# A change to a kernel

A Trainium2 kernel in raw Bass. Each change is traced through the code before it is run; then its result is given, and at the end why.

## The inputs

The reference program's inputs, by name, type and shape:

~~~text
x: float32 [64, 768]
src: int32 [2048]
dst: int32 [2048]
edge_attr_256: float32 [2048, 256]
edge_attr_32: float32 [2048, 32]
node_type_6: int32 [64]
L0_gnn_Wn: float32 [768, 768]
L0_gnn_bn: float32 [768]
L0_gnn_We: float32 [768, 256]
L0_gnn_be: float32 [768]
L0_gnn_W1: float32 [3, 768, 1536]
L0_gnn_b1: float32 [3, 768]
L0_gnn_ln_g: float32 [3, 768]
L0_gnn_ln_b: float32 [3, 768]
L0_gnn_W2: float32 [3, 768, 768]
L0_gnn_b2: float32 [3, 768]
L0_gnn_Wqkv: float32 [2304, 768]
L0_gnn_bqkv: float32 [2304]
L0_gnn_Wo: float32 [768, 768]
L0_gnn_bo: float32 [768]
L0_ffn_slots: float32 [64, 768]
L0_ffn_scale: float32 [64]
L0_ffn_fc1_weight: float32 [64, 768, 48]
L0_ffn_fc1_bias: float32 [64, 48]
L0_ffn_fc2_weight: float32 [64, 48, 768]
L0_ffn_fc2_bias: float32 [64, 768]
L0_ffn_norm_weight: float32 [768]
L1_gnn_W_type: float32 [6, 768, 768]
L1_gnn_b_type: float32 [6, 768]
L1_gnn_msg_W1: float32 [1536, 768]
L1_gnn_msg_b1: float32 [768]
L1_gnn_msg_W2: float32 [768, 768]
L1_gnn_msg_b2: float32 [768]
L1_gnn_edge_W1: float32 [32, 192]
L1_gnn_edge_b1: float32 [192]
L1_gnn_edge_W2: float32 [192, 1]
L1_gnn_edge_b2: float32 [1]
L1_gnn_agg_W1: float32 [768, 768]
L1_gnn_agg_b1: float32 [768]
L1_gnn_agg_W2: float32 [768, 768]
L1_gnn_agg_b2: float32 [768]
L1_gnn_out_W: float32 [768, 768]
L1_gnn_out_b: float32 [768]
L1_gnn_ln_g: float32 [768]
L1_gnn_ln_b: float32 [768]
L1_ffn_enc_w: float32 [768, 64]
L1_ffn_enc_b: float32 [64]
L1_ffn_sw_w: float32 [64, 8]
L1_ffn_sw_b: float32 [8]
L1_ffn_w1: float32 [8, 768, 64]
L1_ffn_b1: float32 [8, 64]
L1_ffn_w2: float32 [8, 64, 768]
L1_ffn_b2: float32 [8, 768]
~~~

## The kernel

This version passes the check below. Parts that the changes do not touch are left out, as marked.

~~~python
import concourse.bass as bass
from concourse import mybir
from contextlib import ExitStack
N = 64
E = 2048
D = 768
HALF = D // 2
P = 128
NI = D // P
NJ = NI // 2
L = 3
DE = 256
DA = 32
H4 = D // 4
HEADS = 8
DH = D // HEADS
HJ = HEADS // 2
F = 48
TYPES = 6
R = 64
X = 8
TE = E // P
NB = N * F // D
SB = N // 32
Q = D // 4
SLOT = 3 * D
RING = 13
EPS = 1e-5
ROW_BE, ROW_BN, ROW_B1, ROW_B2, ROW_BQKV, ROW_BO, ROW_FC1 = 0, 1, 2, 5, 8, 11, 12
ROW_TYPE, ROW_MSG1, ROW_AGG1, ROW_AGG2, ROW_OUT, ROW_FFN1, ROW_EDGE1 = 16, 22, 23, 24, 25, 26, 27
ROW_NORM, ROW_LNG, ROW_LNB, ROW_EDGE2 = 28, 29, 30, 31
ROW_MSG2, ROW_FFN2, ROW_FC2 = 32, 33, 64
C_G, C_B, C_ENCB, C_SCALE = 0, L * NI, 2 * L * NI, 2 * L * NI + 1
COL_PACK = 2 * L * NI + 2
def chunk(i):
    return 3 * (i % 2) + i // 2
def load_order():
    order = [("ef", 0), ("ef", 1), ("We", 0), ("Wn", 0), ("Wn", 1)]
    for l in range(L):
        order += [(f"W1a{l}", 0), (f"W1a{l}", 1), (f"W1b{l}", 0), (f"W1b{l}", 1), (f"W2{l}", 0), (f"W2{l}", 1)]
    order += [(f"W{c}", k) for c in "qkvo" for k in range(2)]
    order += [(f"fc1{b}", k) for b in range(NB) for k in range(2)]
    order += [(f"fc2{b}", k) for b in range(NB) for k in range(2)]
    order += [(f"Wt{t}", k) for t in range(TYPES) for k in range(2)]
    order += [("Wm", k) for k in range(4)]
    order += [(w, k) for w in ("Wm2", "Wg1", "Wg2", "Wout", "w1", "w2") for k in range(2)]
    return order
def part_width(name):
    return {"ef": TE // 2 * DE, "We": 2 * D, "w1": 3 * X * R, "w2": 2 * D}.get(name, SLOT)
LOADS = load_order()
LOAD = {part: k for k, part in enumerate(LOADS)}
COMBINES = ["x0", "slots", "l0", "l1", "l2", "f0", "tok", "g1", "go", "f1"]
POWERS = ["x0", "slots", "l0", "l1", "l2", "f0", "tok", "g1", "go", "f1"]
TURNS = ["x0", "edges", "slots", "l0", "l1", "l2", "nodes", "attn", "tok", "xn1", "h", "x3"]
CHAIN = ["Wm2", "Wg1", "Wg2", "Wout"]
LEFT = 2 * P
GATES = [2, 4, 6, 8]
CONSTS = ["ident", "mix", "iota", "blocks", "small", "pair", "fills", "slotmask", "probs"]
def build(nc, ins, out):
    fp32, bf16, i32, f32r = mybir.dt.float32, mybir.dt.bfloat16, mybir.dt.int32, mybir.dt.float32r
    ALU, ACT, AX = mybir.AluOpType, mybir.ActivationFunctionType, mybir.AxisListType
    ctx = ExitStack()
    with ctx:
        def sb(name, shape, dt=fp32):
            return ctx.enter_context(nc.sbuf_tensor(name, shape, dt))
        def bank(name):
            return ctx.enter_context(nc.psum_tensor(name, [P, 512], fp32))
        def sem(name):
            return ctx.enter_context(nc.semaphore(name))
        ring = sb("ring", [P, RING, SLOT])
        bias = sb("bias", [P, D])
# ... lines 72 to 80 left out
        keep = sb("keep", [P, HALF])
        hrow = sb("hrow", [P, HALF])
        tmp = sb("tmp", [P, HALF])
        cols = sb("cols", [P, NI, N])
        cols2 = sb("cols2", [P, NI, N])
# ... lines 86 to 102 left out
        ramp = sb("ramp", [P, X])
# ... lines 104 to 110 left out
        routesel = sb("routesel", [P, N])
        ident = sb("ident", [P, P])
# ... lines 113 to 125 left out
        small = sb("small", [P, 8])
# ... lines 127 to 133 left out
        encw = sb("encw", [P, NI, R])
        sww = sb("sww", [R, X])
# ... lines 136 to 154 left out
        dispatch_w = sb("dispatch_w", [P, P])
        soft = sb("soft", [P, N])
        soft2 = sb("soft2", [P, 1 + SB, P])
        mx = sb("mx", [P, HJ])
        ssum = sb("ssum", [P, HJ])
        rsum = sb("rsum", [P, HJ])
        enc_t = sb("enc_t", [R, 2, N])
        lg = sb("lg", [P, X])
        pe_ = sb("pe_", [P, X])
        pr = sb("pr", [P, X])
        cand = sb("cand", [P, X])
        route = sb("route", [P, X])
        route4 = sb("route4", [P, X // 2])
        route_pad = sb("route_pad", [N, P])
        T = [bank(f"T{k}") for k in range(3)]
        ACC = [bank(f"ACC{k}") for k in range(4)]
        SM = bank("SM")
        chain_acc = [(ACC[1], ACC[3]), (ACC[2], T[2])]
        arrived = [sem(f"arrived{k}") for k in range(RING)]
        ring_used = sem("ring_used")
        x_in, idx_in, type_in, bias_in, col_in, tail_in = (sem(n) for n in ("x_in", "idx_in", "type_in", "bias_in", "col_in", "tail_in"))
        ew1_clear = sem("ew1_clear")
        rows_made, rows_kept = sem("rows_made"), sem("rows_kept")
        slots_in, ea_in, ew1_in, encw_in, sww_in = (sem(n) for n in ("slots_in", "ea_in", "ew1_in", "encw_in", "sww_in"))
        out_done = sem("out_done")
        consts_made, pool_link = sem("consts_made"), sem("pool_link")
        dve_link, act_link = sem("dve_link"), sem("act_link")
        stats_ready, combined, power_asked, power_done = sem("stats_ready"), sem("combined"), sem("power_asked"), sem("power_done")
        rows_ready, turned_a, turned_b, cols_a, cols_b = sem("rows_ready"), sem("turned_a"), sem("turned_b"), sem("cols_a"), sem("cols_b")
        onehots, onehot_copy, sums_made, spread_ready = sem("onehots"), sem("onehot_copy"), sem("sums_made"), sem("spread_ready")
        edges_made, edges_kept = sem("edges_made"), sem("edges_kept")
        nodes_ready, comb_made, comb_ready = sem("nodes_ready"), sem("comb_made"), sem("comb_ready")
        gate_made, gate_relu, gate_mult, gate_red = sem("gate_made"), sem("gate_relu"), sem("gate_mult"), sem("gate_red")
        gate_asked, gate_exp, gate_ready, gsum_made, gsum_ready = sem("gate_asked"), sem("gate_exp"), sem("gate_ready"), sem("gsum_made"), sem("gsum_ready")
        q_row, k_row, v_row, heads_turned, q_cols, k_cols = (sem(n) for n in ("q_row", "k_row", "v_row", "heads_turned", "q_cols", "k_cols"))
        scores_made, scores_shift, probs_made, probs_turned = sem("scores_made"), sem("scores_shift"), sem("probs_made"), sem("probs_turned")
# ... lines 191 to 193 left out
        hid_made, hid_turned, hid_masked, y_ready, mix_out = sem("hid_made"), sem("hid_turned"), sem("hid_masked"), sem("y_ready"), sem("mix_out")
        typed_ready, typesel_ready = sem("typed_ready"), sem("typesel_ready")
        pair_turned, pq_left, pq_round, pq_rest = (sem(n) for n in ("pair_turned", "pq_left", "pq_round", "pq_rest"))
        tail_bias = sem("tail_bias")
        left_made, left_ready, left_turned, left_cols = (sem(n) for n in ("left_made", "left_ready", "left_turned", "left_cols"))
        right_ready, right_turned, right_cols = (sem(n) for n in ("right_ready", "right_turned", "right_cols"))
        pair_ready, gathered_left, gathered_right, msg_act, msg_dve, scattered = sem("pair_ready"), sem("gathered_left"), sem("gathered_right"), sem("msg_act"), sem("msg_dve"), sem("scattered")
        enc_made, enc_ready, route_made, route_max, route_exp = sem("enc_made"), sem("enc_ready"), sem("route_made"), sem("route_max"), sem("route_exp")
        route_ready, route_turned, routesel_ready = sem("route_ready"), sem("route_turned"), sem("routesel_ready")
        gelu_made, exp_turned, exp_cols, final_ready = sem("gelu_made"), sem("exp_turned"), sem("exp_cols"), sem("final_ready")
        def used(name, part=1):
            return LOAD[name, part] + 1
        def slot(name, part):
            k = LOAD[name, part]
            return ring[:, k % RING, 0:part_width(name)]
        def at(names, name):
            return names.index(name) + 1
        def halves(ap, n=HALF):
            return [(h, ap[h * N:(h + 1) * N, 0:n]) for h in range(2)]
        block = ctx.enter_context(nc.Block())
        @block.sync
        def _(sp):
            sp.dma_start(x0[:, :], ins["x"]).then_inc(x_in, 16)
            for k, (name, part) in enumerate(LOADS):
                if k >= RING:
                    sp.wait_ge(ring_used, k - RING + 1)
                src = ins[name]
                w = part_width(name)
                sp.dma_start(slot(name, part), src[:, part * w:(part + 1) * w]).then_inc(arrived[k % RING], 16)
            sp.wait_ge(final_ready, 1)
            sp.dma_start(out, row[:, :]).then_inc(out_done, 16)
            sp.wait_ge(out_done, 16)
        @block.gpsimd
        def _(pool):
            links = [0]
            def link(op):
                links[0] += 1
                op.then_inc(pool_link, 1)
                pool.wait_ge(pool_link, links[0])
            made = [0]
            def done(op):
                made[0] += 1
                op.then_inc(consts_made, 1)
                pool.wait_ge(consts_made, made[0])
            def diagonal(ap, base, pattern, fill):
                return nc.gpsimd.affine_select(out=ap, in_=ap, pattern=pattern, compare_op=ALU.not_equal, fill=fill,
                                               base=base, channel_multiplier=1)
# ... lines 241 to 255 left out
            def power(name):
                k = POWERS.index(name)
                pool.wait_ge(power_asked, k + 1)
                nc.gpsimd.tensor_tensor(pout[:, k:k + 1], pin[:, k:k + 1], nhalf[:, :], ALU.pow).then_inc(power_done, 1)
# ... lines 260 to 280 left out
            def gate_products(first, last):
                for u in range(first, last):
                    pool.wait_ge(gate_relu, u + 1)
                    if u >= 2:
                        pool.wait_ge(gate_red, u - 1)
                    nc.gpsimd.tensor_tensor(eprod[:, u % 2, :], ehid[:, u % 2, :], rows4[:, 3, :], ALU.mult).then_inc(gate_mult, 1)
            pool.wait_ge(rows_kept, 1)
            gate_products(0, GATES[0])
# ... lines 289 to 296 left out
        def _(pe):
            def mm(o, lhsT, rhs, start=True, stop=True):
                return nc.tensor.matmul(o, lhsT, rhs, start=start, stop=stop)
            def ready(name, part):
                k = LOAD[name, part]
                pe.wait_ge(arrived[k % RING], 16 * (k // RING + 1))
            def combine(name, sums=False):
                k = COMBINES.index(name)
                pe.wait_ge(stats_ready, k + 1)
                last = mm(SM[:, 0:2], mean2[:, :], mv[:, k, :])
                if not sums:
                    last = mm(SM[:, 2:3], diff2[:, :], mv[:, k, 0:1])
                last.then_inc(combined, 1)
            def turn(name, src):
                pe.wait_ge(rows_ready, at(TURNS, name))
                for j in range(NJ):
                    o = T[j // 2][:, (j % 2) * P:(j % 2 + 1) * P]
                    last = nc.tensor.transpose(o, src[:, j * P:(j + 1) * P], ident[:, :])
                    if j == 1:
                        last.then_inc(turned_a, 1)
                last.then_inc(turned_b, 1)
            def pick(k, n=N):
                return ident[:, k:k + 1].to_broadcast([P, n])
            def add_bias(acc, k, stat=None, width=HALF, end=False):
                for h in range(2):
                    last = mm(acc[h * N:(h + 1) * N, 0:width], pick(k) if stat is None else stat,
                              bias[:, h * width:(h + 1) * width], True, end)
                return last
            def product(acc, stationary, name, turn_name=None, first=False, end=True, width=HALF, per=3, n=NI):
                for i in range(n):
                    if turn_name and i == 0:
                        pe.wait_ge(cols_a, at(TURNS, turn_name))
                    if turn_name and i == 4:
                        pe.wait_ge(cols_b, at(TURNS, turn_name))
                    if i % per == 0:
                        ready(name, i // per)
                    w = slot(name, i // per).rearrange("p (i c) -> p i c", i=per)
                    for h in range(2):
                        last = mm(acc[h * N:(h + 1) * N, 0:width], stationary(i),
                                  w[:, i % per, h * width:(h + 1) * width], first and i == 0, end and i == n - 1)
                    if i % per == per - 1:
                        last.then_inc(ring_used, 1)
            def chunks(t):
                return lambda i: t[:, i, :]
# ... lines 341 to 393 left out
            def gate_hidden(first, last):
                for u in range(first, last):
                    acc = ACC[2 + u % 2]
                    if u >= 2:
                        pe.wait_ge(gate_relu, u - 1)
                    mm(acc[:, 0:2 * H4], pick(ROW_EDGE1, P), bias[:, 0:2 * H4], True, False)
                    mm(acc[:, 0:2 * H4], ea[:, u // 2, :], ew1[:, (u % 2) * 2 * H4:(u % 2 + 1) * 2 * H4], False, True)\
                        .then_inc(gate_made, 1)
# ... lines 402 to 455 left out
            for k in range(2):
                add_bias(ACC[3 * (1 - k)], ROW_NORM + k, end=True).then_inc(rows_made, 1)
            combine("f0")
            pe.wait_ge(rows_kept, 2)
            add_bias(ACC[3], ROW_NORM + 2, end=True).then_inc(rows_made, 1)
            combine("tok", sums=True)
            turn("tok", row)
# ... lines 463 to 482 left out
            def fc1(b):
# ... lines 484 to 488 left out
                for i in range(NI):
# ... lines 490 to 495 left out
                    if i % 3 == 2:
                        last.then_inc(ring_used, 1)
            def turn_hidden(k):
                pe.wait_ge(hid_made, 2 * k + 2)
                for j in range(NJ):
                    last = nc.tensor.transpose(T[1 + k][:, j * P:(j + 1) * P], hid[:, k, j * P:(j + 1) * P], ident[:, :])
                last.then_inc(hid_turned, 1)
# ... lines 503 to 508 left out
            for k in range(SB):
# ... lines 510 to 514 left out
                for g in range(4):
# ... lines 516 to 518 left out
                    for j in range(NJ):
                        for c in range(4):
                            last = mm(ACC[k][32 * c:32 * c + 32, 0:Q], hid_t[:, k, j, 32 * g:32 * g + 32],
                                      w[:, j, c * Q:(c + 1) * Q], False, g == 3 and j == NJ - 1)
                    last.then_inc(ring_used, 1)
                    if k == 0 and g == 0:
                        turn_hidden(1)
# ... lines 526 to 537 left out
                product(ACC[0], lambda i: typed[:, t, i, :], f"Wt{t}", end=t == TYPES - 1)
            add_bias(T[2], ROW_AGG2, end=True)
            add_bias(ACC[3], ROW_OUT, end=True).then_inc(tail_bias, 1)
            for f in range(2):
                mm(ACC[1 + f][N:P, 0:HALF], pick(ROW_MSG1), bias[:, f * HALF:(f + 1) * HALF], True, False)
            turn("h", hrow)
            pe.wait_ge(cols_a, at(TURNS, "h"))
            pe.wait_ge(cols_b, at(TURNS, "h"))
            def pq_product(k):
                ready("Wm", k)
                w = slot("Wm", k).rearrange("p (i a c) -> p i a c", i=3, a=2)
                f = k // 2
                for i in range(3 * (k % 2), 3 * (k % 2) + 3):
                    mm(ACC[1 + f][0:N, 0:HALF], cols[:, i, :], w[:, i % 3, 0, :], i == 0, i == NI - 1)
                    last = mm(ACC[1 + f][N:P, 0:HALF], cols[:, i, :], w[:, i % 3, 1, :], False, i == NI - 1)
                last.then_inc(ring_used, 1)
            banks = [(T[0], T[1]), (T[2], SM), (ACC[3], ACC[1])]
            def gather(t, f):
                if t >= 3:
                    pe.wait_ge((msg_act, msg_dve)[f], t - 2)
                for k in range(2):
                    if t == 0 and f == 1:
                        pe.wait_ge((pq_round, pq_rest)[k], 1)
                    last = mm(banks[t % 3][f][:, 0:HALF], pair[:, t * P:(t + 1) * P],
                              pq[:, k, f * HALF:(f + 1) * HALF], k == 0, k == 1)
                last.then_inc((gathered_left, gathered_right)[f], 1)
            def scatter(t):
                pe.wait_ge(msg_act, t + 1)
                pe.wait_ge(msg_dve, t + 1)
                for h in range(2):
                    last = mm(ACC[0][h * N:(h + 1) * N, 0:HALF], to_dst[:, t, :], msg[:, t % 3, h * HALF:(h + 1) * HALF],
                              t == 0, t == TE - 1)
                last.then_inc(scattered, 1)
            for k in range(3):
                pq_product(k)
            pe.wait_ge(pq_left, 1)
            gather(0, 0)
            gather(1, 0)
            pq_product(3)
            gather(0, 1)
            gather(1, 1)
            for t in range(TE):
                if t + 2 < TE:
                    gather(t + 2, 0)
                    gather(t + 2, 1)
                scatter(t)
            def turn_left(src):
                n = turns[0]
                pe.wait_ge(left_ready, n + 1)
                for j in range(2):
                    last = nc.tensor.transpose(T[0][:, j * P:(j + 1) * P], src[:, j * P:(j + 1) * P], ident[:, :])
                last.then_inc(left_turned, 1)
            def turn_right(src):
                n = turns[0]
                pe.wait_ge(right_ready, n + 1)
                nc.tensor.transpose(T[1][:, 0:P], src[:, LEFT:HALF], ident[:, :]).then_inc(right_turned, 1)
                turns[0] += 1
            turns = [0]
            pe.wait_ge(gsum_ready, 1)
            def chain_bias(n, stat):
                for side, (lo, hi) in enumerate(((0, LEFT), (LEFT, HALF))):
                    for h in range(2):
                        mm(chain_acc[n % 2][side][h * N:(h + 1) * N, 0:hi - lo], stat,
                           bias[:, h * HALF + lo:h * HALF + hi], True, False)
# ... lines 602 to 605 left out
            for n, name in enumerate(CHAIN):
                turned = (cols, cols2)[n % 2]
                for side, (lo, hi) in enumerate(((0, LEFT), (LEFT, HALF))):
                    for i in range(NI):
# ... lines 610 to 618 left out
                        for h in range(2):
                            last = mm(chain_acc[n % 2][side][h * N:(h + 1) * N, 0:hi - lo], turned[:, i, :],
                                      w[:, i % 3, h * HALF + lo:h * HALF + hi], n >= 2 and i == 0, i == NI - 1)
                        if side == 1 and i % 3 == 2:
                            last.then_inc(ring_used, 1)
                    if side == 0:
                        last.then_inc(left_made, 1)
                if n < len(CHAIN) - 1:
                    turn_right(row)
            add_bias(ACC[0], ROW_FFN1, width=4 * R)
            combine("go")
            combine("f1")
            turn("x3", row)
            pe.wait_ge(encw_in, 16)
            pe.wait_ge(cols_a, at(TURNS, "x3"))
            pe.wait_ge(cols_b, at(TURNS, "x3"))
            for i in range(NI):
                last = mm(ACC[3][0:R, 0:N], encw[:, i, :], cols[:, i, :], i == 0, i == NI - 1)
            last.then_inc(enc_made, 1)
            pe.wait_ge(enc_ready, 1)
            pe.wait_ge(sww_in, 16)
            mm(T[2][:, 0:X], enc_t[:, :, :], sww[:, :]).then_inc(route_made, 1)
            product(ACC[0], chunks(cols), "w1", width=4 * R)
            pe.wait_ge(route_ready, 1)
            nc.tensor.transpose(ACC[3][:, 0:N], route_pad[:, :], ident[0:N, 0:N]).then_inc(route_turned, 1)
            pe.wait_ge(routesel_ready, 1)
            add_bias(ACC[1], None, routesel[:, :])
            pe.wait_ge(gelu_made, 1)
            for j in range(2):
                last = nc.tensor.transpose(T[0][:, j * P:(j + 1) * P], tmp[:, j * P:(j + 1) * P], ident[:, :])
            last.then_inc(exp_turned, 1)
            pe.wait_ge(exp_cols, 1)
            product(ACC[1], chunks(cols), "w2", per=2, n=4)
        @block.vector
        def _(dve):
            v = nc.vector
            links = [0]
            def link(op):
                links[0] += 1
                op.then_inc(dve_link, 1)
                dve.wait_ge(dve_link, links[0])
            def statistics(name, src, eps, pieces=None):
                k = COMBINES.index(name)
                if pieces is None:
# ... lines 663 to 670 left out
                else:
                    link(v.tensor_tensor(sc[:, k, 0:3], SM[:, 0:3], eps[:, :], ALU.add))
            def moments(name, src, pieces=None):
                k = COMBINES.index(name)
                statistics(name, src, eps3, pieces)
                q = POWERS.index(name)
                v.scalar_tensor_tensor(out=pin[:, q:q + 1], in0=sc[:, k, 2:3], scalar=sc[:, k, 2:3], in1=sc[:, k, 1:2],
                                       op0=ALU.mult, op1=ALU.add).then_inc(power_asked, 1)
            def root(name):
                q = POWERS.index(name)
                dve.wait_ge(power_done, q + 1)
                return pout[:, q:q + 1]
            def normalise(dst, name, src):
                r = root(name)
                k = COMBINES.index(name)
                return v.tensor_scalar(dst, src, sc[:, k, 0:1], r, ALU.subtract, ALU.mult)
            def collect(name, dst=None):
                dve.wait_ge(turned_a, at(TURNS, name))
                v.tensor_copy(cols[:, 0:4, :] if dst is None else dst, T[0][:, 0:4 * N]).then_inc(cols_a, 1)
            def sums_root(name, src, squares, least):
                k, q = COMBINES.index(name), POWERS.index(name)
                link(v.tensor_tensor_reduce(out=squares, in0=src, in1=src, scale=1.0, scalar=0.0, op0=ALU.mult,
                                            op1=ALU.add, accum_out=mv[:, k, 0:1]))
                v.tensor_copy(mv[:, k, 1:2], mv[:, k, 0:1]).then_inc(stats_ready, 1)
                dve.wait_ge(combined, k + 1)
                v.tensor_scalar(pin[:, q:q + 1], SM[:, 0:1], 2.0, least, ALU.mult, ALU.max).then_inc(power_asked, 1)
            v.memset(ew1[:, :], 0.0).then_inc(ew1_clear, 1)
            dve.wait_ge(x_in, 16)
# ... lines 699 to 704 left out
            normalise(row[:, :], "x0", x0[:, :]).then_inc(rows_ready, 1)
            def onehot(o, c0):
                return v.tensor_tensor(o, idxf[:, c0:c0 + TE].unsqueeze(2).to_broadcast([P, TE, N]),
                                       irow[:, :].unsqueeze(1).to_broadcast([P, TE, N]), ALU.is_equal)
# ... lines 709 to 714 left out
            collect("x0")
            v.tensor_copy(ident_b[:, :], ident[:, :]).then_inc(onehots, 1)
            dve.wait_ge(consts_made, at(CONSTS, "blocks"))
            dve.wait_ge(sums_made, 1)
# ... lines 719 to 732 left out
            for k in range(2):
                dve.wait_ge(pair_turned, k + 1)
                v.tensor_copy(pair[:, k * E // 2:(k + 1) * E // 2], ACC[1 + k][:, :].bitcast(bf16)).then_inc(pair_ready, 1)
            dve.wait_ge(ring_used, used("Wn"))
            v.tensor_copy(nodes[:, :], ACC[0][:, 0:HALF]).then_inc(nodes_ready, 1)
            dve.wait_ge(cols_b, at(TURNS, "edges"))
            u = 0
            for l in range(L):
                for j in range(NJ):
                    dve.wait_ge(comb_made, NJ * l + j + 1)
                    v.tensor_tensor(comb[:, j, :, :], T[j][:, 0:4 * N].rearrange("p (q n) -> p q n", q=4),
                                    edges2[:, j, :, :], ALU.add).then_inc(comb_ready, 1)
                if l == 0:
                    dve.wait_ge(type_in, 16)
# ... lines 747 to 803 left out
            collect("attn")
            dve.wait_ge(ring_used, used("Wo"))
            link(v.tensor_tensor(x1[:, :], ACC[2][:, 0:HALF], x1[:, :], ALU.add))
            statistics("f0", x1[:, :], None)
            kf, cf = POWERS.index("f0"), COMBINES.index("f0")
            link(v.scalar_tensor_tensor(out=small[:, 0:1], in0=sc[:, cf, 2:3], scalar=sc[:, cf, 2:3], in1=sc[:, cf, 1:2],
                                        op0=ALU.mult, op1=ALU.add))
            v.tensor_scalar(pin[:, kf:kf + 1], small[:, 0:1], 1.0 + EPS, EPS * EPS, ALU.mult, ALU.add).then_inc(power_asked, 1)
            v.tensor_scalar(small[:, 1:2], small[:, 0:1], (1.0 + EPS) * EPS ** 2, EPS ** 4, ALU.mult, ALU.add)
            dve.wait_ge(rows_kept, 2)
# ... lines 814 to 816 left out
            v.tensor_scalar(keep[:, :], tmp[:, :], root("f0"), None, ALU.mult)
            v.tensor_scalar(row[:, :], tmp[:, :], root("tok"), None, ALU.mult).then_inc(rows_ready, 1)
            collect("tok")
            dve.wait_ge(logits_made, 1)
            v.tensor_reduce(small[:, 1:2], ACC[0][:, 0:N], AX.X, ALU.max, negate=True).then_inc(logits_max, 1)
            dve.wait_ge(soft_made, 1)
            link(v.reciprocal(small[:, 3:4], small[:, 2:3]))
# ... lines 824 to 834 left out
            dve.wait_ge(mixed_made, 1)
            v.tensor_copy(cols[:, 0:4, :], T[1][:, 0:4 * N].rearrange("p (i n) -> p i n", n=N)).then_inc(mixed_a, 1)
            dve.wait_ge(consts_made, at(CONSTS, "slotmask"))
            for k in range(SB):
                dve.wait_ge(hid_turned, k + 1)
                v.tensor_tensor(hid_t[:, k, :, :], T[1 + k][:, 0:HALF].rearrange("p (j n) -> p j n", j=NJ),
                                slotmask[:, :, :], ALU.mult).then_inc(hid_masked, 1)
            dve.wait_ge(mix_out, 1)
            v.tensor_tensor(x2[:, 0:Q], ACC[2][:, 0:Q], x1[:, 0:Q], ALU.add)
            link(v.tensor_tensor(x2[:, Q:HALF], ACC[3][:, 0:Q], x1[:, Q:HALF], ALU.add))
            moments("g1", x2[:, :])
            normalise(keep[:, :], "g1", x2[:, :]).then_inc(rows_ready, 1)
            collect("xn1")
            dve.wait_ge(cols_a, at(TURNS, "xn1"))
            dve.wait_ge(cols_b, at(TURNS, "xn1"))
            for t in range(TYPES):
                v.tensor_tensor(typed[:, t, :, :], cols[:, :, :], typemask[:, t, :].unsqueeze(1).to_broadcast([P, NI, N]),
                                ALU.mult).then_inc(typed_ready, 1)
            dve.wait_ge(ring_used, used(f"Wt{TYPES - 1}"))
            v.tensor_copy(hrow[:, :], ACC[0][:, 0:HALF]).then_inc(rows_ready, 1)
            collect("h")
            dve.wait_ge(tail_bias, 1)
# ... lines 857 to 859 left out
            link(v.tensor_tensor(x2[:, :], x2[:, :], rows4[:, 2, :], ALU.add))
            dve.wait_ge(ring_used, used("Wm", 1))
            link(v.tensor_copy(pq[:, 0, 0:HALF], ACC[1][:, 0:HALF]))
            v.tensor_tensor(pq[:, 1, 0:HALF], ACC[1][:, 0:HALF], pq[:, 0, 0:HALF].bitcast(fp32), ALU.subtract)\
# ... lines 864 to 874 left out
            def left_out(n):
                dve.wait_ge(left_turned, n + 1)
                v.tensor_copy((cols, cols2)[n % 2][:, 0:4, :], T[0][:, 0:LEFT]).then_inc(left_cols, 1)
            dve.wait_ge(scattered, TE)
            v.tensor_copy(row[:, 0:LEFT], ACC[0][:, 0:LEFT]).then_inc(left_ready, 1)
            left_out(0)
            for n, name in enumerate(CHAIN[:-1]):
                for side, cs in enumerate((slice(0, LEFT), slice(LEFT, HALF))):
# ... lines 883 to 885 left out
                    else:
                        dve.wait_ge(ring_used, used(name))
                    acc = chain_acc[n % 2][side][:, 0:cs.stop - cs.start]
                    if name == "Wm2":
                        op = v.tensor_copy(row[:, cs], acc)
                    elif name == "Wg1":
                        op = v.tensor_scalar(row[:, cs], acc, 0.0, None, ALU.max)
                    else:
                        op = v.tensor_tensor(row[:, cs], acc, hbias[:, cs], ALU.add)
                    op.then_inc(left_ready if side == 0 else right_ready, 1)
                    if side == 0:
                        left_out(n + 1)
            acc = chain_acc[(len(CHAIN) - 1) % 2]
            dve.wait_ge(left_made, len(CHAIN))
            link(v.tensor_tensor(tmp[:, 0:LEFT], acc[0][:, 0:LEFT], keep[:, 0:LEFT], ALU.add))
            v.bn_stats(stat6b[:, 0, :], tmp[:, 0:LEFT])
            dve.wait_ge(ring_used, used("Wout"))
            link(v.tensor_tensor(tmp[:, LEFT:HALF], acc[1][:, 0:HALF - LEFT], keep[:, LEFT:HALF], ALU.add))
            moments("go", tmp[:, LEFT:HALF], stat6b)
            ko = COMBINES.index("go")
            link(v.scalar_tensor_tensor(out=hrow[:, :], in0=tmp[:, :], scalar=sc[:, ko, 0:1], in1=rows4[:, 1, :],
                                        op0=ALU.subtract, op1=ALU.mult))
            link(v.scalar_tensor_tensor(out=x3[:, :], in0=hrow[:, :], scalar=root("go"), in1=x2[:, :],
                                        op0=ALU.mult, op1=ALU.add))
            moments("f1", x3[:, :])
            normalise(row[:, :], "f1", x3[:, :]).then_inc(rows_ready, 1)
            collect("x3")
            dve.wait_ge(enc_made, 1)
            v.tensor_scalar(enc_t[:, :, :], ACC[3][0:R, 0:N].unsqueeze(1).to_broadcast([R, 2, N]),
                            colp[0:R, C_ENCB:C_ENCB + 1], None, ALU.add).then_inc(enc_ready, 1)
            dve.wait_ge(route_made, 1)
            link(v.tensor_tensor(lg[:, :], T[2][:, 0:X], tail[:, 0:X], ALU.add))
            v.tensor_reduce(small[:, 4:5], lg[:, :], AX.X, ALU.max, negate=True).then_inc(route_max, 1)
            dve.wait_ge(route_exp, 1)
            link(v.reciprocal(small[:, 6:7], small[:, 5:6]))
            link(v.tensor_scalar(pr[:, :], pe_[:, :], small[:, 6:7], None, ALU.mult))
            link(v.tensor_reduce(small[:, 7:8], pr[:, :], AX.X, ALU.max))
            link(v.scalar_tensor_tensor(out=cand[:, :], in0=pr[:, :], scalar=small[:, 7:8], in1=ramp[:, :],
                                        op0=ALU.is_equal, op1=ALU.mult))
            link(v.tensor_reduce(mx[:, 0:1], cand[:, :], AX.X, ALU.max))
            link(v.tensor_scalar(route[:, :], cand[:, :], mx[:, 0:1], small[:, 7:8], ALU.is_equal, ALU.mult))
            v.tensor_copy(route_pad[:, ROW_FFN2:ROW_FFN2 + X], route[0:N, :]).then_inc(route_ready, 1)
            for h in range(2):
                rows = slice(h * N, (h + 1) * N)
                last = v.tensor_copy(route4[rows, :], route[rows, 4 * h:4 * h + 4])
            link(last)
            dve.wait_ge(route_turned, 1)
            v.tensor_copy(routesel[:, :], ACC[3][:, 0:N]).then_inc(routesel_ready, 1)
            dve.wait_ge(act_link, 1)
            v.tensor_tensor(tmp[:, 0:4 * R].rearrange("p (e r) -> p e r", e=4),
                            hrow[:, 0:4 * R].rearrange("p (e r) -> p e r", e=4),
                            route4[:, :].unsqueeze(2).to_broadcast([P, 4, R]), ALU.mult).then_inc(gelu_made, 1)
            dve.wait_ge(exp_turned, 1)
            v.tensor_copy(cols[:, 0:4, :], T[0][:, 0:4 * N].rearrange("p (i n) -> p i n", n=N)).then_inc(exp_cols, 1)
            dve.wait_ge(ring_used, used("w2"))
            v.tensor_tensor(row[:, :], ACC[1][:, 0:HALF], x3[:, :], ALU.add).then_inc(final_ready, 1)
        @block.scalar
        def _(act):
            a = nc.scalar
            def copy(dst, src):
                return a.activation(dst, src, ACT.Copy)
            def collect(name, dst=None):
                act.wait_ge(turned_b, at(TURNS, name))
                copy(cols[:, 4:6, :] if dst is None else dst,
                     T[1][:, 0:2 * N].rearrange("p (i n) -> p i n", n=N)).then_inc(cols_b, 1)
            act.dma_start(idx[:, :], ins["idx"]).then_inc(idx_in, 16)
            act.dma_start(bias[:, :], ins["bias"]).then_inc(bias_in, 16)
            act.dma_start(slots[:, :], ins["slots"]).then_inc(slots_in, 16)
            act.dma_start(colp[:, :], ins["colp"]).then_inc(col_in, 16)
            act.dma_start(types[:, :], ins["types"].to_broadcast([P, N])).then_inc(type_in, 16)
            act.wait_ge(ew1_clear, 1)
            for t in range(4):
                act.dma_start(ew1[t * DA:(t + 1) * DA, t * H4:(t + 1) * H4], ins["ew1"]).then_inc(ew1_in, 16)
            act.dma_start(ea[:, :, :], ins["ea"].rearrange("p (g e) -> p g e", g=4)).then_inc(ea_in, 16)
            act.dma_start(encw[:, :, :], ins["encw"].rearrange("p (i r) -> p i r", i=NI)).then_inc(encw_in, 16)
            act.dma_start(sww[:, :], ins["sww"]).then_inc(sww_in, 16)
            act.dma_start(tail[:, :], ins["tail"].to_broadcast([P, X + 1])).then_inc(tail_in, 16)
            collect("x0")
            act.wait_ge(ring_used, used("ef"))
            copy(tmp[:, 0:DE], ACC[1][:, 0:DE]).then_inc(edges_kept, 1)
            act.wait_ge(edges_made, 1)
            copy(hrow[:, 0:2 * N], ACC[2][:, 0:2 * N]).then_inc(edges_kept, 1)
            act.wait_ge(ring_used, used("We", 0))
            copy(tmp[:, :], ACC[1][:, 0:HALF]).then_inc(rows_ready, 1)
            e2 = edges2[:, :, :, :].rearrange("p j (h q) n -> p j h q n", q=2)[:, :, :, 1, :]
            act.wait_ge(consts_made, at(CONSTS, "fills"))
# ... lines 972 to 977 left out
            def gate_hidden(first, last):
                for u in range(first, last):
                    act.wait_ge(gate_made, u + 1)
                    if u >= 2:
                        act.wait_ge(gate_mult, u - 1)
                    a.activation(ehid[:, u % 2, :], ACC[2 + u % 2][:, 0:2 * H4], ACT.Relu).then_inc(gate_relu, 1)
# ... lines 984 to 995 left out
            a.activation(gate_e[:, :], gate_z[:, :], ACT.Exp, scale=-1.0).then_inc(gate_exp, 1)
            act.wait_ge(ring_used, used("Wq"))
            copy(qrow, ACC[0][:, 0:HALF]).then_inc(q_row, 1)
            act.wait_ge(heads_turned, 1)
            copy(qt, T[0][0:DH, 0:HJ * P].rearrange("p (j n) -> p j n", j=HJ)).then_inc(q_cols, 1)
            act.wait_ge(ring_used, used("Wv"))
            act.wait_ge(consts_made, at(CONSTS, "probs"))
            copy(vrow, ACC[2][:, 0:HALF]).then_inc(v_row, 1)
# ... lines 1004 to 1015 left out
            act.wait_ge(logits_max, 1)
            a.activation(soft[:, :], ACC[0][:, 0:N], ACT.Exp, bias=small[:, 1:2], accum_out=small[:, 2:3]).then_inc(soft_made, 1)
            act.wait_ge(soft_turned, 1)
            copy(dispatch_w[0:N, 0:N], T[0][0:N, N:P]).then_inc(weights_act, 1)
            act.wait_ge(mixed_made, 1)
            copy(cols[:, 4:6, :], T[2][:, 0:2 * N].rearrange("p (i n) -> p i n", n=N)).then_inc(mixed_b, 1)
            for c in range(4):
                rows = slice(32 * c, 32 * c + 32)
                copy(combine_w[rows, c % 2, :, c // 2 * N:(c // 2 + 1) * N],
                     T[0][rows, P:(1 + SB) * P].rearrange("p (k n) -> p k n", k=SB)[:, :, 0:N]).then_inc(weights_act, 1)
            for b in range(NB):
                act.wait_ge(ring_used, used(f"fc1{b}"))
                a.activation(hid[:, b // 2, b % 2 * Q:(b % 2 + 1) * Q], ACC[b][:, 0:Q], ACT.Gelu).then_inc(hid_made, 1)
            for k in range(SB):
                act.wait_ge(ring_used, used(f"fc2{2 * k + 1}"))
                copy(mixed[:, k, :], ACC[k][:, 0:Q]).then_inc(y_ready, 1)
            collect("xn1")
            collect("h")
            act.wait_ge(ring_used, used("Wm", 3))
            copy(pq[:, 0, HALF:D], ACC[2][:, 0:HALF]).then_inc(pq_round, 1)
            first = [T[0], T[2], ACC[3]]
# ... lines 1037 to 1042 left out
            act.wait_ge(scattered, TE)
            act.wait_ge(left_ready, 1)
            copy(row[:, LEFT:HALF], ACC[0][:, LEFT:HALF]).then_inc(right_ready, 1)
            for n in range(len(CHAIN)):
                act.wait_ge(right_turned, n + 1)
                copy((cols, cols2)[n % 2][:, 4:6, :], T[1][:, 0:2 * N].rearrange("p (i n) -> p i n", n=N)).then_inc(right_cols, 1)
            collect("x3")
            act.wait_ge(route_max, 1)
            a.activation(pe_[:, :], lg[:, :], ACT.Exp, bias=small[:, 4:5], accum_out=small[:, 5:6]).then_inc(route_exp, 1)
            act.wait_ge(ring_used, used("w1"))
            a.activation(hrow[:, 0:4 * R], ACC[0][:, 0:4 * R], ACT.Gelu).then_inc(act_link, 1)
def _weight(w, groups=1):
    import numpy as np
    rows, cols = w.shape
    n = rows // P
    half = n // 2
    order = [half * (i % 2) + i // 2 for i in range(n)]
    return np.ascontiguousarray(w.reshape(n, P, cols)[order].transpose(1, 0, 2)).reshape(P, n * cols)
def _halves(x):
    import numpy as np
    return np.ascontiguousarray(x.reshape(N, 2, HALF).transpose(1, 0, 2)).reshape(P, HALF)
def kernel(**inputs):
# ... lines 1065 to 1097 left out
    bias = np.zeros((P, D), np.float32)
    bias[ROW_BE], bias[ROW_BN], bias[ROW_BO] = g["L0_gnn_be"], g["L0_gnn_bn"], g["L0_gnn_bo"]
# ... lines 1100 to 1103 left out
    bias[ROW_MSG1], bias[ROW_MSG2] = g["L1_gnn_msg_b1"], g["L1_gnn_msg_b2"]
    bias[ROW_AGG1], bias[ROW_AGG2], bias[ROW_OUT] = g["L1_gnn_agg_b1"], g["L1_gnn_agg_b2"], g["L1_gnn_out_b"]
# ... lines 1106 to 1108 left out
    bias[ROW_NORM], bias[ROW_LNG], bias[ROW_LNB] = g["L0_ffn_norm_weight"], g["L1_gnn_ln_g"], g["L1_gnn_ln_b"]
# ... lines 1110 to 1125 left out
    arrays, ins = {}, {}
    for name, v in a.items():
        v = np.ascontiguousarray(v)
        arrays[f"in_{name}"] = v
        ins[name] = nc.dram_tensor(f"in_{name}", v.shape, mybir.dt.from_np(v.dtype), kind="ExternalInput").ap()
    out = nc.dram_tensor("out", (P, HALF), mybir.dt.float32, kind="ExternalOutput").ap()
# ... lines 1132 to 1136 left out
~~~

## The check

Each version is built for the chip and then run in the instruction-level simulator with its race detector on. The run must end, and the outputs must be finite and agree with the reference within bounds. A version can fail by a data race, a semaphore race, a deadlock, NaN or inf, wrong values, a read of memory that it has not written, or a refusal by the build. The simulator fills memory that was never written with NaN and refuses most reads of bytes that still belong to an earlier tile. The race detector takes semaphore waits and drains, with what follows from them, as order. Queue order serves between TensorE's matmuls and transposes, except in the row-tile case below; on another engine it does not order a compute instruction's write after an earlier compute instruction's read, whatever the distance. It also counts as data races, when nothing orders them, two engines on one PSUM bank and 32-partition quadrant, reads included; two matmuls from different row tiles of one tiling mode into one bank and quadrant; and two Pool instructions in which different Q7 cores both read or both write the same 16 partitions, the cores being counted from each operand's start partition. A wait on an engine's compute instruction covers its earlier compute instructions. Most reads of SBUF or PSUM bytes last written under another tensor's name are refused, padding included.

## Change 1, to the kernel above

~~~diff
--- before.py
+++ after.py
@@ -161,9 +161,7 @@
         enc_t = sb("enc_t", [R, 2, N])
         lg = sb("lg", [P, X])
         pe_ = sb("pe_", [P, X])
-        pr = sb("pr", [P, X])
         cand = sb("cand", [P, X])
-        route = sb("route", [P, X])
         route4 = sb("route4", [P, X // 2])
         route_pad = sb("route_pad", [N, P])
         T = [bank(f"T{k}") for k in range(3)]
@@ -176,9 +174,11 @@
         ew1_clear = sem("ew1_clear")
         rows_made, rows_kept = sem("rows_made"), sem("rows_kept")
         slots_in, ea_in, ew1_in, encw_in, sww_in = (sem(n) for n in ("slots_in", "ea_in", "ew1_in", "encw_in", "sww_in"))
+        chunk_in = [sem(f"chunk_in{i}") for i in range(3)]
+        assert LOAD["Wm", 3] + RING >= len(LOADS)
         out_done = sem("out_done")
         consts_made, pool_link = sem("consts_made"), sem("pool_link")
-        dve_link, act_link = sem("dve_link"), sem("act_link")
+        dve_link = sem("dve_link")
         stats_ready, combined, power_asked, power_done = sem("stats_ready"), sem("combined"), sem("power_asked"), sem("power_done")
         rows_ready, turned_a, turned_b, cols_a, cols_b = sem("rows_ready"), sem("turned_a"), sem("turned_b"), sem("cols_a"), sem("cols_b")
         onehots, onehot_copy, sums_made, spread_ready = sem("onehots"), sem("onehot_copy"), sem("sums_made"), sem("spread_ready")
@@ -200,6 +200,7 @@
         pair_ready, gathered_left, gathered_right, msg_act, msg_dve, scattered = sem("pair_ready"), sem("gathered_left"), sem("gathered_right"), sem("msg_act"), sem("msg_dve"), sem("scattered")
         enc_made, enc_ready, route_made, route_max, route_exp = sem("enc_made"), sem("enc_ready"), sem("route_made"), sem("route_max"), sem("route_exp")
         route_ready, route_turned, routesel_ready = sem("route_ready"), sem("route_turned"), sem("routesel_ready")
+        w1_made, exp_ready, left_used = sem("w1_made"), sem("exp_ready"), sem("left_used")
         gelu_made, exp_turned, exp_cols, final_ready = sem("gelu_made"), sem("exp_turned"), sem("exp_cols"), sem("final_ready")
         def used(name, part=1):
             return LOAD[name, part] + 1
@@ -219,6 +220,13 @@
                     sp.wait_ge(ring_used, k - RING + 1)
                 src = ins[name]
                 w = part_width(name)
+                if (name, part) == ("Wm", 3):
+                    for i in range(3):
+                        cs = slice(i * D, (i + 1) * D)
+                        sp.dma_start(slot(name, part)[:, cs], src[:, part * w:(part + 1) * w][:, cs]).then_inc(chunk_in[i], 16)
+                    sp.dma_start(encw[:, :, :], ins["encw"].rearrange("p (i r) -> p i r", i=NI)).then_inc(encw_in, 16)
+                    sp.dma_start(sww[:, :], ins["sww"]).then_inc(sww_in, 16)
+                    continue
                 sp.dma_start(slot(name, part), src[:, part * w:(part + 1) * w]).then_inc(arrived[k % RING], 16)
             sp.wait_ge(final_ready, 1)
             sp.dma_start(out, row[:, :]).then_inc(out_done, 16)
@@ -544,10 +552,13 @@
             pe.wait_ge(cols_a, at(TURNS, "h"))
             pe.wait_ge(cols_b, at(TURNS, "h"))
             def pq_product(k):
-                ready("Wm", k)
+                if k < 3:
+                    ready("Wm", k)
                 w = slot("Wm", k).rearrange("p (i a c) -> p i a c", i=3, a=2)
                 f = k // 2
                 for i in range(3 * (k % 2), 3 * (k % 2) + 3):
+                    if k == 3:
+                        pe.wait_ge(chunk_in[i % 3], 16)
                     mm(ACC[1 + f][0:N, 0:HALF], cols[:, i, :], w[:, i % 3, 0, :], i == 0, i == NI - 1)
                     last = mm(ACC[1 + f][N:P, 0:HALF], cols[:, i, :], w[:, i % 3, 1, :], False, i == NI - 1)
                 last.then_inc(ring_used, 1)
@@ -573,12 +584,14 @@
             pe.wait_ge(pq_left, 1)
             gather(0, 0)
             gather(1, 0)
+            gather(2, 0)
             pq_product(3)
             gather(0, 1)
             gather(1, 1)
             for t in range(TE):
                 if t + 2 < TE:
-                    gather(t + 2, 0)
+                    if t > 0:
+                        gather(t + 2, 0)
                     gather(t + 2, 1)
                 scatter(t)
             def turn_left(src):
@@ -625,9 +638,19 @@
                         last.then_inc(left_made, 1)
                 if n < len(CHAIN) - 1:
                     turn_right(row)
-            add_bias(ACC[0], ROW_FFN1, width=4 * R)
+            for side in range(2):
+                if side == 1:
+                    pe.wait_ge(left_used, 1)
+                for h in range(2):
+                    c0 = h * 4 * R + side * 2 * R
+                    mm(ACC[2 * side][h * N:(h + 1) * N, 0:2 * R], pick(ROW_FFN1), bias[:, c0:c0 + 2 * R], True, False)
+            def keep_warm(n):
+                for _ in range(n):
+                    mm(T[0][:, 0:P], ident[:, :], ident[:, :])
             combine("go")
+            keep_warm(6)
             combine("f1")
+            keep_warm(3)
             turn("x3", row)
             pe.wait_ge(encw_in, 16)
             pe.wait_ge(cols_a, at(TURNS, "x3"))
@@ -635,20 +658,45 @@
             for i in range(NI):
                 last = mm(ACC[3][0:R, 0:N], encw[:, i, :], cols[:, i, :], i == 0, i == NI - 1)
             last.then_inc(enc_made, 1)
-            pe.wait_ge(enc_ready, 1)
-            pe.wait_ge(sww_in, 16)
-            mm(T[2][:, 0:X], enc_t[:, :, :], sww[:, :]).then_inc(route_made, 1)
-            product(ACC[0], chunks(cols), "w1", width=4 * R)
+            for side in range(2):
+                for i in range(NI):
+                    if side == 0 and i % 3 == 0:
+                        ready("w1", i // 3)
+                    if side == 0 and i == 3:
+                        pe.wait_ge(enc_ready, 1)
+                        pe.wait_ge(sww_in, 16)
+                        mm(T[2][:, 0:X], enc_t[:, :, :], sww[:, :]).then_inc(route_made, 1)
+                    w = slot("w1", i // 3).rearrange("p (i c) -> p i c", i=3)
+                    for h in range(2):
+                        c0 = h * 4 * R + side * 2 * R
+                        last = mm(ACC[2 * side][h * N:(h + 1) * N, 0:2 * R], cols[:, i, :], w[:, i % 3, c0:c0 + 2 * R],
+                                  False, i == NI - 1)
+                    if side == 1 and i % 3 == 2:
+                        last.then_inc(ring_used, 1)
+                if side == 0:
+                    last.then_inc(w1_made, 1)
             pe.wait_ge(route_ready, 1)
             nc.tensor.transpose(ACC[3][:, 0:N], route_pad[:, :], ident[0:N, 0:N]).then_inc(route_turned, 1)
+            def exp_turn(j):
+                pe.wait_ge(exp_ready, j + 1)
+                nc.tensor.transpose(T[j][:, 0:P], tmp[:, j * P:(j + 1) * P], ident[:, :]).then_inc(exp_turned, 1)
+            exp_turn(0)
+            for j in range(2):
+                pe.wait_ge(exp_cols, j + 1)
+                ready("w2", j)
+                w = slot("w2", j).rearrange("p (i c) -> p i c", i=2)
+                for i in range(2):
+                    for h in range(2):
+                        last = mm(ACC[1][h * N:(h + 1) * N, 0:HALF], cols2[:, 2 * j + i, :], w[:, i, h * HALF:(h + 1) * HALF],
+                                  j == 0 and i == 0, False)
+                    if j == 0 and i == 0:
+                        exp_turn(1)
+                if j == 0:
+                    last.then_inc(ring_used, 1)
             pe.wait_ge(routesel_ready, 1)
-            add_bias(ACC[1], None, routesel[:, :])
-            pe.wait_ge(gelu_made, 1)
-            for j in range(2):
-                last = nc.tensor.transpose(T[0][:, j * P:(j + 1) * P], tmp[:, j * P:(j + 1) * P], ident[:, :])
-            last.then_inc(exp_turned, 1)
-            pe.wait_ge(exp_cols, 1)
-            product(ACC[1], chunks(cols), "w2", per=2, n=4)
+            for h in range(2):
+                last = mm(ACC[1][h * N:(h + 1) * N, 0:HALF], routesel[:, :], bias[:, h * HALF:(h + 1) * HALF], False, True)
+            last.then_inc(ring_used, 1)
         @block.vector
         def _(dve):
             v = nc.vector
@@ -897,7 +945,8 @@
                         left_out(n + 1)
             acc = chain_acc[(len(CHAIN) - 1) % 2]
             dve.wait_ge(left_made, len(CHAIN))
-            link(v.tensor_tensor(tmp[:, 0:LEFT], acc[0][:, 0:LEFT], keep[:, 0:LEFT], ALU.add))
+            v.tensor_tensor(tmp[:, 0:LEFT], acc[0][:, 0:LEFT], keep[:, 0:LEFT], ALU.add).then_inc(left_used, 1)
+            dve.wait_ge(left_used, 1)
             v.bn_stats(stat6b[:, 0, :], tmp[:, 0:LEFT])
             dve.wait_ge(ring_used, used("Wout"))
             link(v.tensor_tensor(tmp[:, LEFT:HALF], acc[1][:, 0:HALF - LEFT], keep[:, LEFT:HALF], ALU.add))
@@ -916,27 +965,27 @@
             dve.wait_ge(route_made, 1)
             link(v.tensor_tensor(lg[:, :], T[2][:, 0:X], tail[:, 0:X], ALU.add))
             v.tensor_reduce(small[:, 4:5], lg[:, :], AX.X, ALU.max, negate=True).then_inc(route_max, 1)
+            link(v.tensor_reduce(small[:, 7:8], lg[:, :], AX.X, ALU.max))
+            link(v.scalar_tensor_tensor(out=cand[:, :], in0=lg[:, :], scalar=small[:, 7:8], in1=ramp[:, :],
+                                        op0=ALU.is_equal, op1=ALU.mult))
+            link(v.tensor_reduce(mx[:, 0:1], cand[:, :], AX.X, ALU.max))
             dve.wait_ge(route_exp, 1)
             link(v.reciprocal(small[:, 6:7], small[:, 5:6]))
-            link(v.tensor_scalar(pr[:, :], pe_[:, :], small[:, 6:7], None, ALU.mult))
-            link(v.tensor_reduce(small[:, 7:8], pr[:, :], AX.X, ALU.max))
-            link(v.scalar_tensor_tensor(out=cand[:, :], in0=pr[:, :], scalar=small[:, 7:8], in1=ramp[:, :],
-                                        op0=ALU.is_equal, op1=ALU.mult))
-            link(v.tensor_reduce(mx[:, 0:1], cand[:, :], AX.X, ALU.max))
-            link(v.tensor_scalar(route[:, :], cand[:, :], mx[:, 0:1], small[:, 7:8], ALU.is_equal, ALU.mult))
-            v.tensor_copy(route_pad[:, ROW_FFN2:ROW_FFN2 + X], route[0:N, :]).then_inc(route_ready, 1)
             for h in range(2):
                 rows = slice(h * N, (h + 1) * N)
-                last = v.tensor_copy(route4[rows, :], route[rows, 4 * h:4 * h + 4])
-            link(last)
+                v.tensor_scalar(route4[rows, :], cand[rows, 4 * h:4 * h + 4], mx[rows, 0:1], small[rows, 6:7], ALU.is_equal, ALU.mult)
+            v.tensor_scalar(route_pad[:, ROW_FFN2:ROW_FFN2 + X], cand[0:N, :], mx[0:N, 0:1], small[0:N, 6:7],
+                            ALU.is_equal, ALU.mult).then_inc(route_ready, 1)
+            dve.wait_ge(route_ready, 1)
+            for j in range(2):
+                dve.wait_ge(gelu_made, j + 1)
+                cs = slice(2 * j * R, 2 * (j + 1) * R)
+                v.tensor_tensor(tmp[:, cs].rearrange("p (e r) -> p e r", e=2), hrow[:, cs].rearrange("p (e r) -> p e r", e=2),
+                                route4[:, 2 * j:2 * j + 2].unsqueeze(2).to_broadcast([P, 2, R]), ALU.mult).then_inc(exp_ready, 1)
+                dve.wait_ge(exp_turned, j + 1)
+                v.tensor_copy(cols2[:, 2 * j:2 * j + 2, :], T[j][:, 0:P].rearrange("p (i n) -> p i n", n=N)).then_inc(exp_cols, 1)
             dve.wait_ge(route_turned, 1)
             v.tensor_copy(routesel[:, :], ACC[3][:, 0:N]).then_inc(routesel_ready, 1)
-            dve.wait_ge(act_link, 1)
-            v.tensor_tensor(tmp[:, 0:4 * R].rearrange("p (e r) -> p e r", e=4),
-                            hrow[:, 0:4 * R].rearrange("p (e r) -> p e r", e=4),
-                            route4[:, :].unsqueeze(2).to_broadcast([P, 4, R]), ALU.mult).then_inc(gelu_made, 1)
-            dve.wait_ge(exp_turned, 1)
-            v.tensor_copy(cols[:, 0:4, :], T[0][:, 0:4 * N].rearrange("p (i n) -> p i n", n=N)).then_inc(exp_cols, 1)
             dve.wait_ge(ring_used, used("w2"))
             v.tensor_tensor(row[:, :], ACC[1][:, 0:HALF], x3[:, :], ALU.add).then_inc(final_ready, 1)
         @block.scalar
@@ -957,8 +1006,6 @@
             for t in range(4):
                 act.dma_start(ew1[t * DA:(t + 1) * DA, t * H4:(t + 1) * H4], ins["ew1"]).then_inc(ew1_in, 16)
             act.dma_start(ea[:, :, :], ins["ea"].rearrange("p (g e) -> p g e", g=4)).then_inc(ea_in, 16)
-            act.dma_start(encw[:, :, :], ins["encw"].rearrange("p (i r) -> p i r", i=NI)).then_inc(encw_in, 16)
-            act.dma_start(sww[:, :], ins["sww"]).then_inc(sww_in, 16)
             act.dma_start(tail[:, :], ins["tail"].to_broadcast([P, X + 1])).then_inc(tail_in, 16)
             collect("x0")
             act.wait_ge(ring_used, used("ef"))
@@ -1049,8 +1096,12 @@
             collect("x3")
             act.wait_ge(route_max, 1)
             a.activation(pe_[:, :], lg[:, :], ACT.Exp, bias=small[:, 4:5], accum_out=small[:, 5:6]).then_inc(route_exp, 1)
-            act.wait_ge(ring_used, used("w1"))
-            a.activation(hrow[:, 0:4 * R], ACC[0][:, 0:4 * R], ACT.Gelu).then_inc(act_link, 1)
+            for j in range(2):
+                if j == 0:
+                    act.wait_ge(w1_made, 1)
+                else:
+                    act.wait_ge(ring_used, used("w1"))
+                a.activation(hrow[:, 2 * j * R:2 * (j + 1) * R], ACC[2 * j][:, 0:2 * R], ACT.Gelu).then_inc(gelu_made, 1)
 def _weight(w, groups=1):
     import numpy as np
     rows, cols = w.shape
~~~

### Trace

**Step 1. The hunks, in order.**
- Buffers `pr` and `route` are deleted.
- `chunk_in[0..2]` and an assert on `LOAD["Wm", 3]` are added, and `act_link` is removed.
- `w1_made`, `exp_ready` and `left_used` are added.
- SP loads part ("Wm", 3) as three DMAs, then issues `encw` and `sww`, then `continue`s.
- `pq_product(3)` waits on `chunk_in` instead of `arrived`.
- `gather(2, 0)`, into ACC[3], moves ahead of `pq_product(3)`.
- The FFN1 bias is split over ACC[0] and ACC[2], and `keep_warm` writes T[0].
- w1 runs in two sides. The expert turn uses T[0] and T[1] with `cols2`, and the `routesel` bias comes last into ACC[1].
- DVE replaces the `acc[0]` link by `left_used`, rewrites the routing, and splits the expert multiply in two.
- ACT loses two DMAs and splits the Gelu in two.

**Step 2. Does skipping `arrived` upset a later count on that ring slot?** NB is 64*48/768 = 4. The loads number 5+18+8+8+8+12+4+12 = 75, and ("Wm", 3) has index 62, slot 62 % 13 = 10. The next user of slot 10 would be load 75, which does not exist, and the assert reads 75 >= 75. Earlier users 10, 23, 36 and 49 keep their counts 16 to 64. The wait `ring_used >= 50` stands before the branch, so load 49's readers have finished. Each chunk is 768 columns, which is one `i` of the `(i a c)` view with 2*384 columns. Trips i = 3, 4, 5 wait on chunks 0, 1, 2, each with one DMA and the full 16, the only value the Trainium skill's DMA page accepts as landed.

**Step 3. `encw` and `sww` on SP.** Both are still awaited at 16 (`encw_in`, `sww_in`) before their matmuls, and each semaphore has one DMA. SP waits on nothing new, so no cycle forms.

**Step 4. Can `gather(2, 0)` overwrite ACC[3] while ROW_OUT is still being read?** That bias ends with `tail_bias`, and DVE waits on it. Lines 857-859 are left out, but they stand on DVE before the `pq` work. PE passes `pe.wait_ge(pq_left, 1)` first. The tail of the `pq` subtraction is hidden; the existing `gather(0, 0)` rests on the same wait for `pq[:, 0:2, 0:HALF]`. A wait on that DVE instruction covers the earlier ones. The printed ACT lines there read T[1] and ACC[2] only.

Order of `gathered_left`: t = 0, 1, 2 before the loop; trip 0 skips; trip 1 issues t = 3; trip 13 issues t = 15. Sixteen increments in the old order. `gather(5, 0)` into ACC[3] still waits `msg_act >= 3`.

**Step 5. FFN1 bias and ACC[2].** Wout is n = 3, so its left half is in ACC[2] and its right in T[2]. DVE's add reading ACC[2] increments `left_used`, and PE waits for it before side 1. DVE needs only `left_made` 4, already issued by PE, so the two do not block each other. The `bn_stats` that reads `tmp` follows `dve.wait_ge(left_used, 1)`, which does the removed link's work. Later `link` counts come from the shared counter and stay consistent.

**Step 6. Does `keep_warm` collide on T[0]?** Its last reader is `left_out(3)`, which DVE executes before the add that raises `left_used`; PE has waited for that. DVE reads SM, not T[0], during the statistics. `turn("x3", row)` then overwrites T[0] on PE, with matmuls in program order, and `collect` waits `turned_a`. `ident` is finite and [P, P].

**Step 7. The w1 sides.** Columns are c0 = 0, 256 for side 0 and 128, 384 for side 1, within the 512 of each `i`. The bias uses the same c0. `start=True` clears each 64-partition half of each bank once; all products use False. The matmul into T[2] at i = 3 touches another bank, whose last DVE read was linked before the statistics for "go". `enc_ready` depends only on `enc_made`, issued before the loop.

`ring_used` rises at i = 2 and 5 of side 1, to 72 and 73. ACT reads ACC[0] after `w1_made` while PE writes ACC[2], then reads ACC[2] after 73. These are different banks, and neither is written again. ACT's write of `hrow` follows DVE's linked reads through `cols_a` and PE.

**Step 8. Routing values.** Formerly the chosen probability was max(pe)/sum; now it is `1/sum`, since the largest logit gives exp(0) = 1. `cand` compares `lg` with its own fp32 maximum, so equality is exact, and the tie rule by `ramp` stays. `small[:, 7:8]`, `cand` and `mx` are linked one by one. ACT meanwhile reads `lg` and column 4 and writes column 5, other bytes than column 7. The `tensor_scalar` instructions take two fp32 pointer scalars on the same rows as the input, at start 0 or 64. `dve.wait_ge(route_ready, 1)` covers both `route4` writes.

**Step 9. Could the expert ping-pong deadlock?**
- DVE j = 0: `gelu_made` 1, `exp_ready` 1, then it waits `exp_turned` 1.
- PE transposes into T[0]; DVE copies and raises `exp_cols` to 1.
- PE runs i = 0, then `exp_turn(1)` waits `exp_ready` 2. DVE gives it after `gelu_made` 2, which ACT gives without waiting on either.
- PE transposes into T[1], finishes j = 0, waits `exp_cols` 2 and runs j = 1.
- DVE then passes `route_turned`, already met because that transpose precedes `exp_turn(0)`, and writes `routesel`.

T[1]'s last reader, ACT's `collect("x3")`, is covered by `cols_b` 12.

**Step 10. Expert data.** The transpose of `tmp` columns j*128 yields two 64-column groups, placed at `cols2` chunks 2j and 2j+1, the old order. Chunk i of w2 part j matches. `cols` is still the moving source of w1, but DVE now writes `cols2`, whose last readers were the Wout matmuls; `exp_turned` covers them. ACC[1] gets start at j = 0, i = 0 for both halves, and the routed bias adds with False and stops. `ring_used` becomes 74 then 75, and DVE waits 75.

**Step 11. Removed names and room.** The printed uses of `pr`, `route` and `act_link` are all gone. Semaphores grow by five; the printed ones number about 110 and three lines are hidden, well below the 256 the Trainium skill gives. SBUF shrinks.

**Step 12. Weighing.** No suspicion survived. The riskiest new access is the side 1 bias matmul into ACC[2] against DVE's read of Wout, closed by `pe.wait_ge(left_used, 1)`; next is the early gather into ACC[3], closed by `pq_left`. The forecast is that the version runs to the end with matching values.

Verdict before the run: it passes the check (chance of passing: 88 in 100).

### Result

The version passed the check.

## Why change 1 passed

A near version failed with a data race:

~~~text
RaceCondition: Single-core race (core 0)
READ(route4) without proper synchronization with prior op WRITE(route4) which is DVE instruction #193, but this READ is only synchronized with DVE instructions through #192.
Prior Instruction I-1984 : DVE TensorScalarPtr wait:S[dve_link]>=44 out=[dt.float32@route4_set:[[4, 64], [1, 4]]] in=[dt.float32@cand_set:[[8, 64], [1, 4]], dt.float32@mx_set:[[4, 64], [1, 1]], dt.float32@small_set+6:[[8, 64], [1, 1]]] op0=AluOpType.is_equal reverse0=False op1=AluOpType.mult reverse1=False apply_transpose=False is_tensor_scalar_addr=False is_scalar_tensor_tensor=False is_tensor_tensor_scan=False negate_second_output=False 
[cut]
~~~

From that version to this one:

~~~diff
--- before.py
+++ after.py
@@ -977,4 +977,5 @@
             v.tensor_scalar(route_pad[:, ROW_FFN2:ROW_FFN2 + X], cand[0:N, :], mx[0:N, 0:1], small[0:N, 6:7],
                             ALU.is_equal, ALU.mult).then_inc(route_ready, 1)
+            dve.wait_ge(route_ready, 1)
             for j in range(2):
                 dve.wait_ge(gelu_made, j + 1)
~~~

The rewritten routing was the place most easily broken. The old code closed its `route4` writes with `link(last)`. The change removes that, and the two `tensor_scalar` writes of `route4` carry no increment of their own. The new line `dve.wait_ge(route_ready, 1)` replaces it. `route_ready` is raised by the later `route_pad` instruction on DVE, and by the check's rule a wait on an engine's compute instruction covers its earlier compute instructions, so both writes are ordered before the multiply reads `route4[:, 2 * j:2 * j + 2]`.

The near version lacks exactly that line. Its message names a READ of `route4` against a WRITE by DVE instruction #193, I-1984, when the read was ordered only through #192. The printed output spans 64 partitions and 4 columns, which fits the `route4` writes. It is likely the first half, since it carries the wait `dve_link>=44` that follows the reciprocal; the reader is cut and is likely the first expert multiply. `dve.wait_ge(gelu_made, j + 1)` does not help, because ACT's Gelu does not depend on those writes.

The Trainium skill's Vector engine page likewise says the pipeline drain does not make a same-engine read-after-write safe. It also says one intervening Vector instruction removed the stale read, so the near version's effect on a chip is open (not run).

The trace in hindsight. The forecast was right. Step 8 decided it: `dve.wait_ge(route_ready, 1)` "covers both `route4` writes", which is the line whose absence fails the near version. Step 12 ranked other accesses as riskiest and left this one out.

Step 10 is false where it says "`cols` is still the moving source of w1": `mm(o, lhsT, rhs)` receives `cols[:, i, :]` as `lhsT`, so it is the stationary operand and the w1 slot moves. The conclusion about `cols2` is unaffected.

Step 4 rested partly on left-out lines, namely DVE's reads after `tail_bias` and the increment of `pq_left`. The pass settles that doubt for the checker. The recounted load indices, `ring_used` values and net growth of five semaphores (six added, `act_link` removed) agree.

To carry over. When a rewrite removes a `link` between DVE instructions, find for each buffer they write and DVE rereads a wait on that write or on a later DVE compute instruction, or an explicit drain; a wait on another engine's independent work does not order it.
